# A change to a kernel

A Trainium2 kernel in Tile. Each change is traced through the code before it is run; then its result is given, and at the end why.

## The inputs

From the reference program:

~~~python
kernel_name = 'mk_gnn_resnorm_d1_gnn_r8_99b27d'
_drawn_inputs = setup_inputs
def setup_inputs(seed: int=0):
    np.random.seed(seed)
    _w = jnp.asarray
    def _rec_inputs():
        import jax
        import jax.numpy as jnp
        _gk = jax.random.key(seed)
        x = -0.0003713 + 1 * jax.random.normal(jax.random.fold_in(_gk, 1), (6250, 128), jnp.float32)
        _s = jax.random.randint(jax.random.fold_in(_gk, 2), (100000,), 0, 6250, jnp.int32)
        _d = jax.random.randint(jax.random.fold_in(_gk, 3), (100000,), 0, 6250, jnp.int32)
        _loop = jnp.arange(6250, dtype=jnp.int32)
        src = jnp.concatenate([_s, _d, _loop])
        dst = jnp.concatenate([_d, _s, _loop])
        _o = jnp.argsort(dst, stable=True)
        src = src[_o]
        dst = dst[_o]
        edge_attr_128 = 5.93493e-05 + 1.00006 * jax.random.normal(jax.random.fold_in(_gk, 11), (206250, 128), jnp.float32)
        return (x, src, dst, edge_attr_128)
    x, src, dst, edge_attr_128 = _rec_inputs()
    def _L0_gnn_setup():
        import jax, jax.numpy as jnp
        import numpy as np
        N_NODES = 12500
        N_EDGES = 75000
        HIDDEN = 128
        key = jax.random.key(seed)
        ks = jax.random.split(key, 12)
        s = 0.05
        x = jax.random.normal(ks[0], (N_NODES, HIDDEN), dtype=jnp.float32)
        edge_index = jax.random.randint(ks[1], (2, N_EDGES), 0, N_NODES, dtype=jnp.int64)
        edge_features = jax.random.normal(ks[2], (N_EDGES, HIDDEN), dtype=jnp.float32)
        global_feat = jax.random.normal(ks[3], (1, HIDDEN), dtype=jnp.float32)
        W_c = jax.random.normal(ks[4], (3 * HIDDEN, HIDDEN), dtype=jnp.float32) * s
        b_c = jnp.zeros((HIDDEN,), dtype=jnp.float32)
        W1 = jax.random.normal(ks[5], (HIDDEN, HIDDEN), dtype=jnp.float32) * s
        b1 = jnp.zeros((HIDDEN,), dtype=jnp.float32)
        W2 = jax.random.normal(ks[6], (HIDDEN, HIDDEN), dtype=jnp.float32) * s
        b2 = jnp.zeros((HIDDEN,), dtype=jnp.float32)
        W3 = jax.random.normal(ks[7], (HIDDEN, HIDDEN), dtype=jnp.float32) * s
        b3 = jnp.zeros((HIDDEN,), dtype=jnp.float32)
        return {'x': x, 'edge_index': edge_index, 'edge_features': edge_features, 'global_feat': global_feat, 'W_c': W_c, 'b_c': b_c, 'W1': W1, 'b1': b1, 'W2': W2, 'b2': b2, 'W3': W3, 'b3': b3}
    _L0_gnn_all = _L0_gnn_setup()
    _L0_gnn_in = {k: v for k, v in _L0_gnn_all.items() if k in ('global_feat', 'W_c', 'b_c', 'W1', 'b1', 'W2', 'b2', 'W3', 'b3')}
    del _L0_gnn_all
    return {'x': x, 'src': src, 'dst': dst, 'edge_attr_128': edge_attr_128, 'L0_gnn_global_feat': _L0_gnn_in['global_feat'], 'L0_gnn_W_c': _L0_gnn_in['W_c'], 'L0_gnn_b_c': _L0_gnn_in['b_c'], 'L0_gnn_W1': _L0_gnn_in['W1'], 'L0_gnn_b1': _L0_gnn_in['b1'], 'L0_gnn_W2': _L0_gnn_in['W2'], 'L0_gnn_b2': _L0_gnn_in['b2'], 'L0_gnn_W3': _L0_gnn_in['W3'], 'L0_gnn_b3': _L0_gnn_in['b3']}
def setup_inputs(seed=0):
    import zlib
    import numpy as np
    out = dict(_drawn_inputs(seed))
    spreads = {'L0_gnn_b_c': (0.0, 0.8),
     'L0_gnn_b1': (0.0, 0.8),
     'L0_gnn_b2': (0.0, 0.303),
     'L0_gnn_b3': (0.0, 0.1)}
    factors = {}
    for name, (base, spread) in spreads.items():
        noise = np.random.default_rng([zlib.crc32(name.encode()), seed]).standard_normal(out[name].shape)
        drawn = base * np.exp(spread * noise) if base else spread * noise
        out[name] = jnp.asarray(drawn.astype(out[name].dtype))
    for name, factor in factors.items():
        out[name] = (out[name] * factor).astype(out[name].dtype)
    return out
~~~

## The kernel

This version passes the check below. Parts that the changes do not touch are left out, as marked.

~~~python
from contextlib import ExitStack
import concourse.bass as bass
import concourse.tile as tile
from concourse import mybir
from concourse._compat import with_exitstack
F32 = mybir.dt.float32
BF16 = mybir.dt.bfloat16
I32 = mybir.dt.int32
I16 = mybir.dt.int16
U8 = mybir.dt.uint8
AF = mybir.ActivationFunctionType
ALU = mybir.AluOpType
DVE = mybir.EngineType.DVE
PSUM = bass.MemoryType.PSUM
P = 128
# ... lines 16 to 22 stand in the diff
QUAD = 4
PAIRS = LOAD_COLS // 2
THREE = 3
# ... lines 26 to 29 left out
CHUNK_ROWS = 1024
PLACES = 2
FILL = 4
# ... lines 33 to 43 stand in the diff
def kernel_body(
    ctx: ExitStack,
    tc: tile.TileContext,
# ... lines 47 to 59 left out
):
    nc = tc.nc
    N, D = x.shape
    E = edge_attr.shape[0]
    assert D == P and E >= P
    NB = N // BL + 1
    TB = sum(g[0] for g in GROUPS)
    NC = 2 * TB
    KB = QUAD * (NB + 1)
# ... lines 69 to 73 left out
    W = D + 1
    groups = []
    s0 = c0 = 0
    for n, (pairs, size, sub) in enumerate(GROUPS):
        c1 = TC if n == len(GROUPS) - 1 else min(TC, c0 + size)
        s1 = s0 + pairs
        rows = (c1 - c0) * P + (s1 - s0) * 2 * P
        nsc = (rows + NB * (sub * P - 1)) // (sub * P)
        groups.append((c0, c1, sub, nsc, s0, s1))
        c0, s0 = c1, s1
# ... lines 84 to 87 left out
    C_MAX = max(max(g[1] - g[0], 2 * (g[5] - g[4])) for g in groups)
    B_MAX = max(g[5] - g[4] for g in groups)
    Q_MAX = 2 * B_MAX // QUAD
    assert Q_MAX <= 128
    const = ctx.enter_context(tc.tile_pool(name="const", bufs=1))
    dram = ctx.enter_context(tc.tile_pool(name="dram", bufs=1, space=bass.MemoryType.DRAM))
# ... lines 94 to 118 left out
    z_x = dram.tile([P, N], F32, name="z_x")
    fold = const.tile([P, 2, D], F32, name="fold")
    z_bias = const.tile([P, 1], F32, name="z_bias")
# ... lines 122 to 129 left out
    def put_dma(engine, out, in_):
        ins = engine.dma_start(out, in_).ins
        if put["last"] is not None:
            tc.add_manual_dep(ins, put["last"].name, NO_SYNC, reason="one order of all transfers")
        put["last"] = ins
    def rows_dma(out, in_):
        for _ in range(2):
# ... lines 137 to 139 left out
    def sync_dma(out, in_):
        put_dma(nc.sync, out, in_)
    def node_rows_of(pool, n0, n, bufs=2):
        t = pool.tile([P, 4, D], F32, name="x_sb", bufs=bufs)
        if n // P:
            sync_dma(t[:, :n // P, :],
                             x[n0:n0 + n // P * P, :].rearrange("(b p) d -> p b d", p=P))
        if n % P:
            sync_dma(t[:n % P, n // P, :], x[n0 + n // P * P:n0 + n, :])
        return t
    with ExitStack() as phase:
        keep = phase.enter_context(tc.tile_pool(name="keep", bufs=1))
# ... lines 152 to 160 stand in the diff
        iota_ps = ps.tile([P, BL], F32, name="iota_ps")
        nc.vector.tensor_copy(iota_ps, iota_f[:, :BL])
        src_i = keep.tile([P, TC], I32, name="src_i")
# ... lines 164 to 167 left out
        pair_i = keep.tile([PN, NC], I32, name="pair_i")
# ... lines 169 to 174 left out
        same_h = keep.tile([KB, KB], BF16, name="same_h")
        earlier_h = keep.tile([KB, KB], BF16, name="earlier_h")
        minus = keep.tile([KB, KB], F32, name="minus")
# ... lines 178 to 183 left out
        def scratch(name):
            return per.tile([P, STEP * (NB + 1)], F32, name=name, bufs=1)
# ... lines 186 to 195 left out
        def node_codes(g):
            c0, c1, _, _, s0, s1 = groups[g]
            if c1 > c0:
                part, node, wrap = whole_nodes(src_i[:, c0:c1], c1 - c0)
# ... lines 200 to 211 left out
            if s1 > s0:
                a, b = 2 * s0, 2 * s1
                part, node, wrap = whole_nodes(pair_i[:, a:b], b - a)
# ... lines 215 to 221 left out
        def fill_rows(g):
            if g >= G:
                return []
            place = place_of[g]
            r0, r1 = filled_to[place], max(filled_to[place], rows_of[g])
            filled_to[place] = r1
            def one(r):
                k = min(FILL, (r1 - r) // P)
                sync_dma(
                    places[place][r:r + P * k, :].rearrange("(p k) c -> p (k c)", p=P),
                    fill[:, :k * W])
            return [lambda r=r: one(r) for r in range(r0, r1, P * FILL)]
        offs_of, pos_of, slot_of, pair_of = {}, {}, {}, {}
        def positions(g):
            c0, c1, sub, nsc, s0, s1 = groups[g]
            sc = sub * P
            steps = []
# ... lines 239 to 251 stand in the diff
                a, b = parts[k]
                n = b - a
                flat = hots_p.tile([P, NB * PART_COLS], BF16, name="ib")[:, :NB * n]
                ib = flat.rearrange("p (b g) -> p b g", b=NB)
                in_block[k] = flat, ib
# ... lines 257 to 267 stand in the diff
            def count_set(t):
                ib = pairs_in.tile([PN, STEP, NB + 1], BF16, name="pair_ib")
                in_set[t] = ib
                cols = slice(2 * s0 + t, 2 * s0 + t + STEP)
                nc.vector.tensor_tensor(
                    ib, pair_block[:, cols].unsqueeze(2).to_broadcast([PN, STEP, NB + 1]),
                    iota_ps[:PN, :NB + 1].unsqueeze(1).to_broadcast([PN, STEP, NB + 1]),
                    op=ALU.is_equal)
                small = whole(ps.tile([P, 4, P], F32, name="small", bufs=2))
                small_of[t] = small
                for q in range(per_set):
                    nc.tensor.matmul(
                        small[:KB, 500 + q:501 + q],
                        ib[:, q * QUAD:(q + 1) * QUAD].rearrange("p t b -> p (t b)"),
                        ones_h[:PN, :1], start=True, stop=True)
            def even_set(t):
                q0 = t // QUAD
                even_i = per.tile([KB, per_set], I32, name="even_i")
                small = small_of[t]
# ... lines 287 to 303 stand in the diff
                for q in range(per_set):
                    nc.tensor.matmul(
                        pr[:, q * QUAD * NB:(q + 1) * QUAD * NB], ones_h[:KB, :PN],
                        spread[:, q].rearrange("k (t b) -> k t b", b=NB + 1)[:, :, :NB],
                        start=False, stop=(q == per_set - 1))
            def slot_set(t):
                nc.vector.tensor_reduce(
                    slot_of[g][:PN, t:t + STEP],
                    small_of.pop(t)[:PN, :STEP * NB].rearrange("p (t b) -> p t b", b=NB),
                    axis=mybir.AxisListType.X, op=ALU.max)
# ... lines 314 to 330 stand in the diff
                                 start=True, stop=True)
            def all_sets3():
                got["all"] = per.tile([P, NB], F32, name="all")
                nc.vector.tensor_copy(got["all"], small_of.pop("all")[:, 256:256 + NB])
            def goals():
                small = whole(ps.tile([P, 4, P], F32, name="small", bufs=2))
                small_of["goals"] = small
                goal = per.tile([1, QUAD, NB + 1], F32, name="goal")
                nc.vector.tensor_copy(goal[:, :, :NB],
                                      got["next"][:1].unsqueeze(1).to_broadcast([1, QUAD, NB]))
                nc.vector.memset(goal[:, :, NB:], FAR)
                nc.tensor.matmul(small[:KB, :1], goal.rearrange("p t b -> p (t b)"),
                                 ones[:1, :1], start=True, stop=True)
            def goals2():
                small = small_of["goals"]
# ... lines 346 to 354 stand in the diff
                half_i = per.tile([KB, 3, Q_MAX], I32, name="half_i", bufs=1)
                jump = per.tile([KB, Q_MAX, 2, QUAD], BF16, name="jump")
                nc.vector.tensor_scalar(half_i[:, 0, :quads], by, 0.5, None, op0=ALU.mult)
                nc.vector.tensor_scalar(half_i[:, 1, :quads], half_i[:, 0, :quads], 8, None,
                                        op0=ALU.arith_shift_right)
                nc.vector.tensor_scalar(half_i[:, 2, :quads], half_i[:, 0, :quads], 255, None,
                                        op0=ALU.bitwise_and)
                for h in range(2):
                    nc.vector.tensor_tensor(
                        jump[:, :quads, h],
                        quad_of[:, h].unsqueeze(1).to_broadcast([KB, quads, QUAD]),
                        half_i[:, 1 + h, :quads].unsqueeze(2).to_broadcast([KB, quads, QUAD]),
                        op=ALU.mult)
                got["jump"] = jump
            def pair_set(t):
                q0 = t // QUAD
# ... lines 371 to 377 stand in the diff
                for q in range(per_set):
                    for h in range(2):
                        nc.tensor.matmul(small[:, q * QUAD:(q + 1) * QUAD], past[:, q],
                                         got["jump"][:, q0 + q, h], start=(h == 0), stop=(h == 1))
            def pair_set2(t):
                at = small_of.pop(("pair", t))[:, :STEP].rearrange("p (b two) -> p b two", two=2)
                for n in range(2):
                    rows = slice(64 * n, 64 * n + 64)
                    nc.vector.tensor_scalar(pair_of[g][rows, t // 2:(t + STEP) // 2],
                                            at[rows, :, n], half_p[rows], None, op0=ALU.add)
            def count2(k):
                if k == 0:
                    small = ps.tile([P, 4, P], F32, name="small", bufs=2)
                    got["sum"] = by_col(small.rearrange("p a b -> p (a b)"))
                n = parts[k][1] - parts[k][0]
                for j0 in range(0, n, POS_COLS):
                    j1 = min(n, j0 + POS_COLS)
# ... lines 395 to 397 left out
            def totals():
# ... lines 399 to 406 left out
                begin = per.tile([2, NB], BF16, name="begin")
# ... lines 408 to 412 left out
                    nc.vector.tensor_add(size_f, size_f, got["all"])
# ... lines 414 to 457 left out
            def place(k, j0, j1):
                m = j1 - j0
                pr = by_col(ps.tile([P, 4, P], F32, name="small", bufs=2)
                            .rearrange("p a b -> p (a b)"))[:, :, :m]
# ... lines 462 to 466 left out
                nc.tensor.matmul(pr, scale_h,
                                 got["begin"].unsqueeze(2).to_broadcast([2, NB, m]),
                                 start=False, stop=True)
                got[k, j0] = pr
            def place2(k, j0, j1):
                a = parts[k][0]
                m = j1 - j0
                at = by_col(scratch("first")[:, :512])[:, :, :m]
# ... lines 475 to 481 stand in the diff
                end_t = per.tile([NB, 1], F32, name="end_t")
                nc.tensor.transpose(small[:NB, 0, :], got["end"], ident)
                nc.vector.tensor_copy(end_t, small[:NB, 0, :1])
                ended = per.tile([NB, NSC_MAX], F32, name="ended")
                nc.vector.tensor_scalar(ended[:, :nsc], chunk_i[:, :nsc], end_t, None,
                                        op0=ALU.is_ge)
                offs = per.tile([1, NSC_MAX], I32, name="offs", bufs=4)
                offs_of[g] = offs
                flat = ps.tile([P, 4, P], F32, name="small", bufs=2).rearrange("p a b -> p (a b)")
                nc.tensor.matmul(flat[:1, :nsc], ones[:NB, :1], ended[:, :nsc],
                                 start=True, stop=True)
# ... lines 493 to 509 stand in the diff
                    steps.append(all_sets3)
                if k:
                    steps.append(lambda k=k: count2(k - 1))
            if parts:
                steps.append(lambda: count2(len(parts) - 1))
            elif sets:
                steps.append(all_sets3)
            steps.append(totals)
            todo = []
# ... lines 519 to 526 left out
            if parts and todo:
                steps.append(lambda: scan(0))
                steps += todo
                todo = []
# ... lines 531 to 533 left out
            todo = []
            for k, (a, b) in enumerate(parts):
                for j0 in range(0, b - a, POS_COLS):
                    j1 = min(b - a, j0 + POS_COLS)
                    if j1 == b - a and k + 1 < len(parts):
                        steps.append(lambda k=k: scan(k + 1))
                    steps.append(lambda k=k, j0=j0, j1=j1: place(k, j0, j1))
                    todo.append(lambda k=k, j0=j0, j1=j1: place2(k, j0, j1))
                    if len(todo) > 1:
                        steps.append(todo.pop(0))
            steps += todo
            steps.append(chunk_map)
            return steps
        def reduce_steps(g):
            _, _, sub, nsc, _, _ = groups[g]
# ... lines 549 to 555 stand in the diff
                chunks[i] = t
                sync_dma(
# ... lines 558 to 570 stand in the diff
                                             bias=chunks[i][:, lo + j, D:W], scale=-1.0)
                    nc.scalar.activation(hot[:, :m], hot[:, :m], AF.Relu, bias=ones[:, :1],
                                         scale=-1.0)
                    return
                nc.vector.scalar_tensor_tensor(
                    hot[:, :m], chunks[i][:, lo:lo + m, D:W].to_broadcast([P, m, BL]),
                    code_of(g), iota_ps.unsqueeze(1).to_broadcast([P, m, BL]),
# ... lines 578 to 625 stand in the diff
                    add()
            steps.append(end)
            return steps
        def node_rows():
            steps = []
            def flat():
                return ps.tile([P, 4, P], F32, name="small", bufs=2)
            def combine():
                turn = per.tile([P, 2, D], F32, name="turn", bufs=1)
# ... lines 635 to 647 left out
            def biases():
                small = flat()
                nc.tensor.matmul(small[:, 0, :1], w_sb["w1"], c_bias, start=True, stop=True)
                nc.vector.tensor_add(z_bias, small[:, 0, :1], cols[:, 1:2])
                nc.vector.tensor_scalar(neg_b2, cols[:, 2:3], -1.0, None, op0=ALU.mult)
                b2_all = per.tile([P, P], F32, name="b2_all", bufs=1)
                nc.vector.tensor_scalar(b2_all, ones, cols[:, 2:3], None, op0=ALU.mult)
                small = flat()
# ... lines 656 to 685 stand in the diff
            plain = [(g, "row", c, min(LOAD_COLS, min(b, T) - c), P)
                     for c in range(a, min(b, T), LOAD_COLS)]
            if R and b == TC:
                plain.append((g, "row", T, 1, R))
            pairs = [(g, "pair", t, min(PAIRS, s1 - t), P) for t in range(s0, s1, PAIRS)]
            mixed = sorted([((k + 0.5) / len(l), l[0][1], l[k]) for l in (plain, pairs) if l
                            for k in range(len(l))])
            pieces += [m[2] for m in mixed]
        rows_at, sets_at = {}, {}
        def load_rows(i):
            if i >= len(pieces):
                return
            g, kind, c, k, r = pieces[i]
            if kind == "pair":
                two = rows_p.tile([P, LOAD_COLS, W], F32, name="rows")
                rows_dma(two[:PN, :2 * k, :D],
                         edge_attr[:E0, :].rearrange("(p t) d -> p t d",
                                                     p=PN)[:, 2 * c:2 * (c + k), :])
                rows_at[i] = two
                return
            rows = rows_p.tile([P, LOAD_COLS, W], F32, name="rows")
            rows_at[i] = rows
            if r == P:
                rows_dma(
                    rows[:, :k, :D],
                    edge_attr[E0:E0 + P * T, :].rearrange("(p t) d -> p t d",
                                                          p=P)[:, c:c + k, :])
            else:
                rows_dma(rows[:r, 0, :D], edge_attr[E0 + P * T:, :])
        def late(i):
            return pieces[i][0] > G - len(TAIL) and pieces[i][1] == "row"
        def code_rows(i, ahead):
            if i >= len(pieces) or late(i) == ahead:
                return
            g, kind, c, k, r = pieces[i]
            if kind == "pair":
                nc.scalar.copy(rows_at[i][:PN, :2 * k, D:W],
                               pair_low[:, 2 * c:2 * (c + k)].unsqueeze(2))
                return
            copy = nc.scalar.copy if ahead else nc.gpsimd.tensor_copy
            copy(rows_at[i][:r, :k, D:W], low[:r, c:c + k].unsqueeze(2))
        def units(i):
            if i >= len(pieces) or pieces[i][1] != "pair":
                return []
            k = pieces[i][3]
            return [(i, lo, min(THREE, k - lo), n) for lo in range(0, k, THREE) for n in range(2)]
        hot_of, sorted_of = {}, {}
        def compare(unit):
            i, lo, m, n = unit
            g, _, c, _, _ = pieces[i]
            slot = slot_of[g]
            hot = sort_p.tile([P, THREE, P], F32, name="sort_hot")
            hot_of[unit] = hot
            for j in range(m):
                at = 2 * (c - groups[g][4] + lo + j) + n
                nc.scalar.activation(hot[:PN, j], by_slot[:PN], AF.Abs,
                                     bias=slot[:PN, at:at + 1], scale=-1.0)
            nc.scalar.activation(hot[:PN, :m], hot[:PN, :m], AF.Relu, bias=ones[:PN, :1],
                                 scale=-1.0)
        def gather(unit):
            i, lo, m, n = unit
            hot = hot_of.pop(unit)
            out = ps.tile([P, THREE, W], F32, name="sorted", bufs=2)
            sorted_of[unit] = out
            for j in range(m):
                nc.tensor.matmul(out[:, j, :], hot[:PN, j],
                                 rows_at[i][:PN, 2 * (lo + j) + n, :], start=True, stop=True)
        def settle(unit):
            i, lo, m, n = unit
            if i not in sets_at:
                sets_at[i] = sets_p.tile([P, PAIRS, 2, W], F32, name="pairs")
            out = sorted_of.pop(unit)
# ... lines 758 to 776 stand in the diff
                rows_at.pop(i)
                rows = sets_at.pop(i)
                dst = places[place_of[g]][:rows_of[g], :].rearrange("(n two) c -> n (two c)", two=2)
                last = rows_of[g] // 2 - 1
            else:
                rows = rows_at.pop(i)
                dst = places[place_of[g]][:rows_of[g], :]
            for j in range(k):
                if kind == "pair":
                    at = pair_of[g][:, c - groups[g][4] + j:c - groups[g][4] + j + 1]
                    s = nc.gpsimd.indirect_dma_start(
                        out=dst, out_offset=bass.IndirectOffsetOnAxis(ap=at, axis=0),
                        in_=rows[:, j].rearrange("p a b -> p (a b)"), in_offset=None,
                        bounds_check=last, oob_is_err=False)
                else:
                    at = pos_of[g][:r, c - groups[g][0] + j:c - groups[g][0] + j + 1]
                    s = nc.gpsimd.indirect_dma_start(
                        out=dst, out_offset=bass.IndirectOffsetOnAxis(ap=at, axis=0),
                        in_=rows[:r, j, :], in_offset=None)
                tc.declare_no_dep(s.ins, group="scatter",
                                  reason="no two edges of a group have one position")
                tc.add_to_no_dep_group("scatter", s.ins)
        def tables():
# ... lines 800 to 802 left out
            part = part_f[:KB]
            at = per.tile([KB, 6], F32, name="at_k", bufs=1)
# ... lines 805 to 842 left out
        with tc.manual_schedule(engines={ET.PE, ET.DVE, ET.Activation, ET.SP}):
# ... lines 844 to 851 left out
            put["todo"] = fill_rows(0)
            sync_dma(src_i[:, c1:T], by_part[:, c1:])
            sync_dma(pair_i, src[:E0].rearrange("(p t) -> p t", p=PN))
            if R:
                sync_dma(src_i[:R, T:TC], src[E0 + P * T:].rearrange("(p o) -> p o", o=1))
# ... lines 857 to 869 stand in the diff
            sync_dma(wc_sb, w_c.rearrange("(k p) d -> p k d", p=P))
            for name, w in (("w1", w1), ("w2", w2), ("w3", w3)):
                sync_dma(w_sb[name], w)
# ... lines 873 to 915 stand in the diff
    ps = ctx.enter_context(tc.tile_pool(name="ps_mlp", bufs=1, space=PSUM))
    tiles = [(n0, min(4 * P, N - n0)) for n0 in range(0, N, 4 * P)]
    order = tiles[-1:] + tiles[:-1]
    parts = [order[:4]] + [order[i:i + 3] for i in range(4, len(order), 3)]
    h1, h2, sub_z, x_of = {}, {}, {}, {}
    def blocks(w):
        return [(lo, hi, r) for lo, hi, r in ((0, w // P, P), (w // P, -(-w // P), w % P))
                if lo < hi]
    def z_of(layer, n0, w):
        z = ps.tile([P, 4 * P], F32, name="z_ps", bufs=6)
# ... lines 926 to 952 left out
    def last_layer(now, n0, w):
        mv, stats, at = now["mv"], now["stats"], now["at"]
        y_ps = ps.tile([P, 4, D], F32, name="y_ps", bufs=2)
        h = h2.pop(n0)
        for q0 in range(0, w, P):
# ... lines 958 to 961 left out
        for lo, hi, r in blocks(w):
# ... lines 963 to 972 left out
    def norm(now, last):
# ... lines 974 to 981 left out
        for _ in range(3):
# ... lines 983 to 985 left out
        if last:
            minus = work.tile([P, 16], F32, name="minus")[:, :nb]
            nc.vector.scalar_tensor_tensor(minus, mv[:, :nb, 0], -1.0, g,
                                           op0=ALU.mult, op1=ALU.mult)
        for n0, w, y, at in now["done"]:
# ... lines 991 to 1005 left out
    for n0, w in order:
        zx_of[n0] = work.tile([P, 4 * P], F32, name="zx_sb", bufs=len(tiles))
        sync_dma(zx_of[n0][:, :w], z_x[:, n0:n0 + w])
    for n0, w in order:
        x_of[n0] = node_rows_of(work, n0, w, bufs=len(tiles))
        for lo, hi, r in blocks(w):
# ... lines 1012 to 1014 left out
    with tc.manual_schedule(engines={ET.PE, ET.DVE, ET.Activation, ET.SP}):
        part_of = {t: k for k, part in enumerate(parts) for t in part}
        now = None
        z_of(1, *order[0])
        for step in range(len(order) + 2):
            first, second, third = (order[k] if 0 <= k < len(order) else None
# ... lines 1021 to 1040 left out
def kernel(**inputs):
# ... lines 1042 to 1046 left out
    for name in _INS:
        a = np.ascontiguousarray(inputs[name])
        arrays[f"in_{name}"] = a
        args.append(nc.dram_tensor(f"in_{name}", a.shape, mybir.dt.from_np(a.dtype),
                                   kind="ExternalInput").ap())
    args.append(nc.dram_tensor("out_0", inputs["x"].shape, F32, kind="ExternalOutput").ap())
# ... lines 1053 to 1056 left out
~~~

## The check

Each version is built for the chip and then run in the instruction-level simulator with its race detector on. The run must end, and the outputs must be finite and agree with the reference within bounds. A version can fail by a data race, a semaphore race, a deadlock, NaN or inf, wrong values, a read of memory that it has not written, or a refusal by the build. The simulator fills memory that was never written with NaN and refuses most reads of bytes that still belong to an earlier tile. Tile gives a tile its slot at its first write; tiles of one tag take their slots in the order in which the code first writes them, while other ready work may be reordered; a deadlock over slots is found when the kernel is built.

## Change 1, to the kernel above

~~~diff
--- before.py
+++ after.py
@@ -16,7 +16,7 @@
 BL = 2 * P
 EPS = 1e-5
 GROUPS = ((0, 60, 2), (70, 50, 2), (90, 50, 2), (130, 60, 2), (140, 90, 2), (170, 80, 2),
-          (0, 160, 2), (0, 70, 2))
+          (0, 150, 2), (0, 70, 1), (0, 27, 1))
 LOAD_COLS = 6
 PN = 104
 STEP = 20
@@ -33,11 +33,12 @@
 HALF = 4
 POS_COLS = 20
 PART_COLS = 60
-AHEAD = (0.75, 0.95, None, 0.75)
+SCATTER = 1.25
+LOADED, CODED, COMPARED, GATHERED, SETTLED = 34.0, 21.0, 17.5, 14.0, 10.5
+PREP, SUM, FILLED = 0.85, 0.97, 0.75
+NODES = (2, 6)
 SUMS = 3
-LEAD = 8
-CODED = 5
-COMPARED = 4
+ROWS = 12
 TABLES = 6
 NO_SYNC = mybir.DependencyInfo(mybir.DependencyClass.NoSync, mybir.DependencyReason.SCHED_ONLY)
 @with_exitstack
@@ -152,9 +153,9 @@
         per = phase.enter_context(tc.tile_pool(name="per", bufs=2))
         hots_p = phase.enter_context(tc.tile_pool(name="in_block", bufs=3))
         pairs_in = phase.enter_context(tc.tile_pool(name="pairs_in", bufs=2))
-        rows_p = phase.enter_context(tc.tile_pool(name="rows", bufs=LEAD + 2))
-        sets_p = phase.enter_context(tc.tile_pool(name="sets", bufs=5))
-        chunks_p = phase.enter_context(tc.tile_pool(name="chunks", bufs=4))
+        rows_p = phase.enter_context(tc.tile_pool(name="rows", bufs=ROWS))
+        sets_p = phase.enter_context(tc.tile_pool(name="sets", bufs=6))
+        chunks_p = phase.enter_context(tc.tile_pool(name="chunks", bufs=5))
         sort_p = phase.enter_context(tc.tile_pool(name="sort", bufs=5))
         hots = phase.enter_context(tc.tile_pool(name="hots", bufs=4))
         ps = phase.enter_context(tc.tile_pool(name="ps", bufs=1, space=PSUM))
@@ -239,13 +240,8 @@
             sets = range(0, 2 * (s1 - s0), STEP)
             quads = 2 * (s1 - s0) // QUAD
             per_set = STEP // QUAD
-            if sets:
-                slot_of[g] = per.tile([P, 2 * B_MAX], F32, name="slot", bufs=2)
-                pair_of[g] = per.tile([P, B_MAX], I32, name="pair", bufs=2)
             parts = [(a, min(c1, a + PART_COLS)) for a in range(c0, c1, PART_COLS)]
             in_block, so_far, got = {}, {}, {}
-            pos = per.tile([P, C_MAX], I32, name="pos", bufs=3)
-            pos_of[g] = pos
             def by_col(t):
                 return t[:, :NB * POS_COLS].rearrange("p (b g) -> p b g", b=NB)
             def count(k):
@@ -257,11 +253,17 @@
                 nc.vector.tensor_tensor(
                     ib, block[:, a:b].unsqueeze(1).to_broadcast([P, NB, n]),
                     iota_ps[:, :NB].unsqueeze(2).to_broadcast([P, NB, n]), op=ALU.is_equal)
-            evens = starts = earlier = None
-            if sets:
-                evens = per.tile([KB, Q_MAX], BF16, name="evens", bufs=2)
-                starts = per.tile([KB, Q_MAX], F32, name="starts", bufs=2)
-                earlier = per.tile([KB, Q_MAX], F32, name="earlier", bufs=1)
+            own = {}
+            def opened():
+                if parts:
+                    pos_of[g] = per.tile([P, C_MAX], I32, name="pos", bufs=3)
+                if sets:
+                    slot_of[g] = per.tile([P, 2 * B_MAX], F32, name="slot", bufs=2)
+                    pair_of[g] = per.tile([P, B_MAX], I32, name="pair", bufs=2)
+                    own["evens"] = per.tile([KB, Q_MAX], BF16, name="evens", bufs=2)
+                    own["starts"] = per.tile([KB, Q_MAX], F32, name="starts", bufs=2)
+                    own["earlier"] = per.tile([KB, Q_MAX], F32, name="earlier", bufs=1)
+            steps.append(opened)
             in_set, small_of = {}, {}
             def whole(t):
                 return t.rearrange("p a b -> p (a b)")
@@ -287,17 +289,17 @@
                 nc.vector.tensor_scalar(even_i, small[:KB, 500:500 + per_set], 1.0, None,
                                         op0=ALU.add)
                 nc.vector.tensor_scalar(even_i, even_i, 510, None, op0=ALU.bitwise_and)
-                nc.vector.tensor_copy(evens[:, q0:q0 + per_set], even_i)
+                nc.vector.tensor_copy(own["evens"][:, q0:q0 + per_set], even_i)
                 nc.tensor.matmul(small[:KB, 506:506 + per_set], lower_h,
-                                 evens[:, q0:q0 + per_set], start=True, stop=True)
+                                 own["evens"][:, q0:q0 + per_set], start=True, stop=True)
             def rank_set(t):
                 q0 = t // QUAD
                 small = small_of[t]
-                nc.vector.tensor_copy(starts[:, q0:q0 + per_set], small[:KB, 506:506 + per_set])
+                nc.vector.tensor_copy(own["starts"][:, q0:q0 + per_set], small[:KB, 506:506 + per_set])
                 spread = pairs_in.tile([KB, per_set, P], BF16, name="spread")[:, :, :KB]
                 nc.vector.tensor_tensor(
                     spread, unit_h.unsqueeze(1).to_broadcast([KB, per_set, KB]),
-                    starts[:, q0:q0 + per_set].unsqueeze(2).to_broadcast([KB, per_set, KB]),
+                    own["starts"][:, q0:q0 + per_set].unsqueeze(2).to_broadcast([KB, per_set, KB]),
                     op=ALU.mult)
                 pr = small[:PN, :STEP * NB]
                 nc.tensor.matmul(pr, rank_h, in_set.pop(t)[:, :, :NB], start=True, stop=False)
@@ -314,17 +316,17 @@
             def all_sets():
                 small = whole(ps.tile([P, 4, P], F32, name="small", bufs=2))
                 small_of["all"] = small
-                nc.tensor.matmul(small[:KB, :quads], same_h, evens[:, :quads],
+                nc.tensor.matmul(small[:KB, :quads], same_h, own["evens"][:, :quads],
                                  start=True, stop=True)
-                nc.tensor.matmul(small[:KB, 128:128 + quads], earlier_h, evens[:, :quads],
+                nc.tensor.matmul(small[:KB, 128:128 + quads], earlier_h, own["evens"][:, :quads],
                                  start=True, stop=True)
             def all_sets2():
                 small = small_of["all"]
                 total = per.tile([KB, Q_MAX], F32, name="total", bufs=1)
                 nc.vector.tensor_tensor_scan(total[:, :quads], ones[:KB, :quads],
                                              small[:KB, :quads], 0.0, op0=ALU.mult, op1=ALU.add)
-                nc.vector.tensor_sub(earlier[:, :quads], total[:, :quads], small[:KB, :quads])
-                nc.vector.tensor_add(earlier[:, :quads], earlier[:, :quads],
+                nc.vector.tensor_sub(own["earlier"][:, :quads], total[:, :quads], small[:KB, :quads])
+                nc.vector.tensor_add(own["earlier"][:, :quads], own["earlier"][:, :quads],
                                      small[:KB, 128:128 + quads])
                 nc.tensor.matmul(small[:, 256:256 + NB],
                                  total[:, quads - 1:quads].to_broadcast([KB, P]), first_of,
@@ -346,9 +348,9 @@
                 base = per.tile([KB, 1], F32, name="base")
                 nc.vector.tensor_copy(base, small[:KB, :1])
                 nc.vector.scalar_tensor_tensor(
-                    earlier[:, :quads], earlier[:, :quads], base, starts[:, :quads],
+                    own["earlier"][:, :quads], own["earlier"][:, :quads], base, own["starts"][:, :quads],
                     op0=ALU.add, op1=ALU.subtract)
-                nc.tensor.matmul(small[:KB, 128:128 + quads], minus, earlier[:, :quads],
+                nc.tensor.matmul(small[:KB, 128:128 + quads], minus, own["earlier"][:, :quads],
                                  start=True, stop=True)
             def goals3():
                 by = small_of.pop("goals")[:KB, 128:128 + quads]
@@ -371,7 +373,7 @@
                 past = pairs_in.tile([KB, per_set, P], BF16, name="spread")
                 nc.vector.tensor_tensor(
                     past, twice[:KB].unsqueeze(1).to_broadcast([KB, per_set, P]),
-                    starts[:, q0:q0 + per_set].unsqueeze(2).to_broadcast([KB, per_set, P]),
+                    own["starts"][:, q0:q0 + per_set].unsqueeze(2).to_broadcast([KB, per_set, P]),
                     op=ALU.is_ge)
                 small = whole(ps.tile([P, 4, P], F32, name="small", bufs=2))
                 small_of["pair", t] = small
@@ -475,7 +477,7 @@
                 nc.vector.tensor_mul(at, got.pop((k, j0)), in_block[k][1][:, :, j0:j1])
                 with nc.allow_low_precision("whole numbers below 2^24"):
                     nc.vector.tensor_reduce(
-                        pos[:, a - c0 + j0:a - c0 + j1], at.rearrange("p b g -> p g b"),
+                        pos_of[g][:, a - c0 + j0:a - c0 + j1], at.rearrange("p b g -> p g b"),
                         axis=mybir.AxisListType.X, op=ALU.add)
             def chunk_map():
                 small = ps.tile([P, 4, P], F32, name="small", bufs=2)
@@ -493,17 +495,19 @@
                 nc.vector.tensor_scalar(offs[:, :nsc], flat[:1, :nsc], float(NB - 1), float(BL),
                                         op0=ALU.min, op1=ALU.mult)
             for t in sets:
+                steps.append(lambda t=t: count_set(t))
                 if t:
                     steps.append(lambda t=t: rank_set(t - STEP))
-                steps.append(lambda t=t: count_set(t))
+                steps.append(lambda t=t: even_set(t))
                 if t:
                     steps.append(lambda t=t: slot_set(t - STEP))
-                steps.append(lambda t=t: even_set(t))
             if sets:
+                steps.append(lambda: None)
                 steps.append(lambda: rank_set(sets[-1]))
                 steps.append(all_sets)
                 steps.append(lambda: slot_set(sets[-1]))
                 steps.append(all_sets2)
+                steps.append(lambda: None)
             for k in range(len(parts)):
                 steps.append(lambda k=k: count(k))
                 if k == 0 and sets:
@@ -549,7 +553,9 @@
             per_load = min(8, CHUNK_ROWS // (sub * P))
             src_rows = places[place_of[g]]
             loads = [(s, min(per_load, nsc - s)) for s in range(0, nsc, per_load)]
-            chunks, hot_of = {}, {}
+            halves = [(i, lo, min(HALF, k * sub - lo)) for i, (_, k) in enumerate(loads)
+                      for lo in range(0, k * sub, HALF)]
+            chunks, hots_of = {}, {}
             def load(i):
                 s, k = loads[i]
                 t = chunks_p.tile([P, CHUNK_ROWS // P, W], F32, name="chunks")
@@ -558,13 +564,12 @@
                     t[:, :k * sub].rearrange("p (s j) c -> p s (j c)", j=sub),
                     src_rows[s * sub * P:(s + k) * sub * P, :].rearrange(
                         "(s p j) c -> p s (j c)", p=P, j=sub))
-            def match(i, lo):
-                s, k = loads[i]
-                m = min(HALF, k * sub - lo)
+            def match(n):
+                i, lo, m = halves[n]
                 hot = hots.tile([P, HALF, BL], F32, name="hot")
-                hot_of[i, lo] = hot
+                hots_of[n] = hot
                 by, of = TAIL[g - G] if g >= G - len(TAIL) else (0, 1)
-                if i % of < by:
+                if n % of < by:
                     codes = iota_f[:, int(code_of(g)):int(code_of(g)) + BL]
                     for j in range(m):
                         nc.scalar.activation(hot[:, j], codes, AF.Abs,
@@ -578,48 +583,50 @@
                     op0=ALU.subtract, op1=ALU.is_equal)
             at_of = {}
             pending = []
-            def product(i, q):
-                k = loads[i][1]
-                t = chunks[i]
-                part = ps.tile([P, 2, BL], F32, name="part", bufs=SUMS)
-                for s in range(q, min(k, q + 2)):
-                    for j in range(sub):
-                        nc.tensor.matmul(part[:, s - q, :], t[:, s * sub + j, :D],
-                                         hot_of[i, (s * sub + j) // HALF * HALF][
-                                             :, (s * sub + j) % HALF],
-                                         start=(j == 0), stop=(j == sub - 1))
-                if q + 2 >= k:
+            def product(n):
+                i, lo, m = halves[n]
+                t, hot = chunks[i], hots_of.pop(n)
+                for q in range(lo // sub, (lo + m) // sub, 2):
+                    part = ps.tile([P, 2, BL], F32, name="part", bufs=SUMS)
+                    to = min((lo + m) // sub, q + 2)
+                    for s in range(q, to):
+                        for j in range(sub):
+                            nc.tensor.matmul(part[:, s - q, :], t[:, s * sub + j, :D],
+                                             hot[:, s * sub + j - lo],
+                                             start=(j == 0), stop=(j == sub - 1))
+                    pending.append((i, q, to, part))
+                    while len(pending) > SUMS - 1:
+                        add()
+                if n + 1 == len(halves) or halves[n + 1][0] != i:
                     del chunks[i]
-                    for lo in range(0, k * sub, HALF):
-                        del hot_of[i, lo]
-                pending.append((i, q, part))
             def add():
-                i, q, part = pending.pop(0)
+                i, q, to, part = pending.pop(0)
                 s0, k = loads[i]
                 if q == 0:
                     _, at_of[i] = nc.values_load_multi_w_load_instructions(
                         offs_of[g][:, s0:s0 + k], engines=[DVE], min_val=0,
                         max_val=(NB - 1) * BL,
                         skip_runtime_bounds_check_because="it is held under the last block")
-                for s in range(q, min(k, q + 2)):
+                for s in range(q, to):
                     here = sums_t[:, bass.ds(at_of[i][s], BL)]
                     nc.vector.tensor_add(here, here, part[:, s - q, :])
-                if q + 2 >= k:
+                if to == k:
                     del at_of[i]
             steps = []
-            n = len(loads)
-            for i in range(min(2, n)):
-                steps.append(lambda i=i: load(i))
-            for i in range(n):
-                def one(i=i):
-                    if i + 2 < n:
-                        load(i + 2)
-                    for lo in range(0, loads[i][1] * sub, HALF):
-                        match(i, lo)
-                    for q in range(0, loads[i][1], 2):
-                        product(i, q)
-                        while len(pending) > SUMS - 1:
-                            add()
+            ahead = 3
+            def begin():
+                for i in range(min(ahead, len(loads))):
+                    load(i)
+                match(0)
+            steps.append(begin)
+            for n in range(len(halves)):
+                def one(n=n):
+                    i, lo, _ = halves[n]
+                    if lo == 0 and i + ahead < len(loads):
+                        load(i + ahead)
+                    if n + 1 < len(halves):
+                        match(n + 1)
+                    product(n)
                 steps.append(one)
             def end():
                 while pending:
@@ -656,30 +663,53 @@
                 nc.tensor.matmul(small[:, 0, :], ones[:1, :], b3_row, start=True, stop=False)
                 nc.tensor.matmul(small[:, 0, :], b2_all, w_sb["w3"], start=False, stop=True)
                 nc.vector.tensor_copy(b3_all, small[:, 0, :])
-            x_ts = {}
+            of = {}
+            blocks_at = list(range(0, -(-N // P), 4))
+            def span(b0):
+                return b0 * P, min(N, (b0 + 4) * P)
+            def fetch(b0):
+                n0, n1 = span(b0)
+                of[b0] = node_rows_of(per, n0, n1 - n0)
             def turn(b0):
-                n0, n1 = b0 * P, min(N, (b0 + 4) * P)
-                x_sb = node_rows_of(per, n0, n1 - n0)
                 turned = flat()
-                for b in range(b0, -(-n1 // P)):
+                x_sb = of.pop(b0)
+                for b in range(b0, -(-span(b0)[1] // P)):
                     r = min(P, N - b * P)
                     nc.tensor.transpose(turned[:, b - b0, :r], x_sb[:r, b - b0, :], ident[:r, :r])
-                x_ts[b0] = per.tile([P, 4 * P], F32, name="x_t", bufs=1)
-                nc.vector.tensor_copy(x_ts[b0][:, :n1 - n0],
-                                      turned.rearrange("p b n -> p (b n)")[:, :n1 - n0])
+                of["turn", b0] = turned
+            def turn2(b0):
+                n0, n1 = span(b0)
+                x_t = per.tile([P, 4 * P], F32, name="x_t", bufs=1)
+                nc.vector.tensor_copy(x_t[:, :n1 - n0], of.pop(("turn", b0)).rearrange(
+                    "p b n -> p (b n)")[:, :n1 - n0])
+                of["x", b0] = x_t
             def first(b0):
-                n0, n1 = b0 * P, min(N, (b0 + 4) * P)
+                n0, n1 = span(b0)
                 z_ps = flat().rearrange("p b n -> p (b n)")
-                nc.tensor.matmul(z_ps[:, :n1 - n0], fold[:, 0, :], x_ts.pop(b0)[:, :n1 - n0],
+                nc.tensor.matmul(z_ps[:, :n1 - n0], fold[:, 0, :], of.pop(("x", b0))[:, :n1 - n0],
                                  start=True, stop=True)
+                of["z", b0] = z_ps
+            def first2(b0):
+                n0, n1 = span(b0)
                 z_sb = per.tile([P, 4 * P], F32, name="z_sb", bufs=1)
-                nc.vector.tensor_scalar(z_sb[:, :n1 - n0], z_ps[:, :n1 - n0], z_bias, None,
-                                        op0=ALU.add)
-                sync_dma(z_x[:, n0:n1], z_sb[:, :n1 - n0])
-            steps += [combine, biases]
-            for b0 in range(0, -(-N // P), 4):
-                steps.append(lambda b0=b0: turn(b0))
-                steps.append(lambda b0=b0: first(b0))
+                nc.vector.tensor_scalar(z_sb[:, :n1 - n0], of.pop(("z", b0))[:, :n1 - n0], z_bias,
+                                        None, op0=ALU.add)
+                of["out", b0] = z_sb
+            def store(b0):
+                n0, n1 = span(b0)
+                sync_dma(z_x[:, n0:n1], of.pop(("out", b0))[:, :n1 - n0])
+            steps += [combine, lambda: fetch(0), biases]
+            for k, b0 in enumerate(blocks_at):
+                def one(k=k, b0=b0):
+                    if k:
+                        store(blocks_at[k - 1])
+                    if k + 1 < len(blocks_at):
+                        fetch(blocks_at[k + 1])
+                    turn(b0)
+                steps.append(one)
+                for step in (turn2, first, first2):
+                    steps.append(lambda step=step, b0=b0: step(b0))
+            steps.append(lambda: store(blocks_at[-1]))
             return steps
         pieces = []
         for g, (a, b, _, _, s0, s1) in enumerate(groups):
@@ -758,19 +788,6 @@
             for h in range(2):
                 nc.scalar.copy(sets_at[i][64 * n:64 * n + 64, lo:lo + m, h, :],
                                out[64 * h:64 * h + 64, :m, :])
-        def sort_steps(i):
-            first, second, third = (units(i + COMPARED - k) for k in range(3))
-            steps = []
-            for u in range(max(len(first), len(second), len(third))):
-                def one(u=u):
-                    if u < len(third):
-                        settle(third[u])
-                    if u < len(second):
-                        gather(second[u])
-                    if u < len(first):
-                        compare(first[u])
-                steps.append(one)
-            return steps
         def scatter_rows(i):
             g, kind, c, k, r = pieces[i]
             if kind == "pair":
@@ -857,13 +874,20 @@
             nc.gpsimd.iota(chunk_i, pattern=[[1, NSC_MAX]], base=0, channel_multiplier=0,
                            allow_small_or_imprecise_dtypes=True)
             nc.gpsimd.memset(sums_t, 0.0)
-            for i in range(LEAD):
-                load_rows(i)
+            begins = []
+            now = 0.0
+            for _, _, _, k, _ in pieces:
+                begins.append(now)
+                now += SCATTER * k
+            for i, t in enumerate(begins):
+                if t < LOADED:
+                    load_rows(i)
             while put["todo"]:
                 put["todo"].pop(0)()
             node_codes(0)
-            for i in range(CODED):
-                code_rows(i, True)
+            for i, t in enumerate(begins):
+                if t < CODED:
+                    code_rows(i, True)
             for step in positions(0):
                 step()
             tables()
@@ -873,43 +897,47 @@
             for i, v in enumerate((b_c, b1, b2, global_feat.rearrange("o d -> (o d)"))):
                 sync_dma(cols[:, i:i + 1], v.rearrange("(p o) -> p o", o=1))
             sync_dma(b3_row, b3.rearrange("(o d) -> o d", o=1))
-            i = 0
             assert G > 6
-            nodes = []
+            events = []
+            def when(t, step):
+                events.append((t, len(events), step))
+            def over(steps, t0, t1):
+                for k, step in enumerate(steps):
+                    when(t0 + (k + 0.5) / len(steps) * (t1 - t0), step)
+            for i, t in enumerate(begins):
+                if t >= LOADED:
+                    when(t - LOADED, lambda i=i: load_rows(i))
+                if t >= CODED:
+                    when(t - CODED, lambda i=i: code_rows(i, True))
+                mine = units(i)
+                for u, unit in enumerate(mine):
+                    late_by = SCATTER * pieces[i][3] * u / len(mine)
+                    when(t - COMPARED + late_by, lambda unit=unit: compare(unit))
+                    when(t - GATHERED + late_by, lambda unit=unit: gather(unit))
+                    when(t - SETTLED + late_by, lambda unit=unit: settle(unit))
+                when(t, lambda i=i: (code_rows(i, False), scatter_rows(i)))
+            nodes, held = node_rows(), 0
             for g in range(G):
                 mine = [q for q in range(len(pieces)) if pieces[q][0] == g]
+                t0 = begins[mine[0]]
+                t1 = begins[mine[-1]] + SCATTER * pieces[mine[-1]][3]
                 prep = []
                 for k in range(g + 1 + (g > SOONER), min(G, g + 2 + (g >= SOONER))):
                     prep += [lambda k=k: node_codes(k)] + positions(k)
-                sums = reduce_steps(g - 1) if g else []
-                if g == 3:
-                    nodes = node_rows()
-                other = nodes[:-(-len(nodes) // (6 - g))] if 3 <= g < 6 else []
-                if 3 <= g < 6:
-                    nodes = nodes[len(other):]
-                filled = fill_rows(g + 1)
-                done = [0, 0, 0, 0]
-                for q in mine:
-                    load_rows(i + LEAD)
-                    code_rows(i + CODED, True)
-                    code_rows(i, False)
-                    scatter_rows(i)
-                    now = [sort_steps(i)]
-                    i += 1
-                    for w, todo in enumerate((prep, sums, other, filled)):
-                        share = (q - mine[0] + 1) / len(mine)
-                        if w == 2:
-                            share = (share - 0.8) / 0.15
-                        else:
-                            share = share / AHEAD[w]
-                        share = max(0.0, min(1.0, share))
-                        upto = int(round(len(todo) * share))
-                        now.append(todo[done[w]:upto])
-                        done[w] = upto
-                    for _, _, step in sorted(
-                            (((k + 0.5) / len(part), w, step) for w, part in enumerate(now)
-                             for k, step in enumerate(part)), key=lambda t: t[:2]):
-                        step()
+                if NODES[0] <= g < NODES[1]:
+                    upto = len(nodes) * (g + 1 - NODES[0]) // (NODES[1] - NODES[0])
+                    part = nodes[held:upto]
+                    held = upto
+                    middle = t0 + PREP * (t1 - t0)
+                    over(part, middle, t1)
+                    over(prep, t0, middle)
+                else:
+                    over(prep, t0, t0 + PREP * (t1 - t0))
+                if g:
+                    over(reduce_steps(g - 1), t0, t0 + SUM * (t1 - t0))
+                over(fill_rows(g + 1), t0, t0 + FILLED * (t1 - t0))
+            for _, _, step in sorted(events, key=lambda e: e[:2]):
+                step()
             for step in reduce_steps(G - 1):
                 step()
     work = ctx.enter_context(tc.tile_pool(name="work", bufs=1))
~~~

### Trace

1. The hunks in order.
 - `GROUPS`: last two entries become `(0, 150, 2), (0, 70, 1), (0, 27, 1)`, so G goes from 8 to 9.
 - Constants: `AHEAD`, `LEAD` and old `CODED`/`COMPARED` go; a time scale, `NODES = (2, 6)` and `ROWS = 12` come.
 - Pools: rows 10 to 12 slots, sets 5 to 6, chunks 4 to 5.
 - `positions`: `pos`, `slot`, `pair`, `evens`, `starts`, `earlier` are made in a step `opened`.
 - Set steps: `count_set(t)` moves ahead of `rank_set(t - STEP)`; empty steps added. Tag `small` (PSUM, bufs=2).
 - `reduce_steps`: works per half; tags `chunks`, `hot`, `part`.
 - `node_rows`: `turn`/`first` split into `fetch`, `turn`, `turn2`, `first`, `first2`, `store`; tags `small`, `x_sb`, `x_t`, `z_sb`.
 - `sort_steps` removed; load, code, compare, gather, settle, scatter become timed events, sorted, under `manual_schedule`.

2. Group sizes. TB = 600, NC = 1200, E0 = 104·1200 = 124800. The remaining 81450 edges give T = 636, R = 42, TC = 637. The column sizes 60+50+50+60+90+80+150+70+27 sum to 637, so every column is covered. NB = 6250//256 + 1 = 25. Group 7: nsc = (8960 + 25·127)//128 = 94. Group 8: (3456 + 3175)//128 = 51. How `code_of`, `place_of` and `TAIL` treat a ninth group is left out.

3. Does the new reduction lose a product? With sub = 2, a half has m = 4 and `range(lo // 2, (lo + 4) // 2, 2)` gives one `part`. With sub = 1, m = 4 gives two. Group 8's last load has k = 3: q = 0 with to = 2, then q = 2 with to = 3 = k, where `if to == k` drops `at_of`. Group 7's last load has k = 6: halves of 4 and 2. All chunks are summed. Live `part` tiles: two pending plus one being written, 3 = `SUMS`, and `add()` runs before the next. Chunks: i to i+3 live, 4 of 5. Hots: n and n+1, 2 of 4. These fit.

4. Are slots and positions traced before use? Group 0 spans 10 pieces · 7.5 = 75. `positions(1)` spreads over 0 to 63.75, and the first compare of group 1 comes at 75 − 17.5 = 57.5, about 90% through. The slot steps lie in the first half of the list, so they come first. `pair_of` is complete by 63.75, before scatter at 75. `code_rows` at 75 − 21 follows `node_codes(1)`, which is the first prep step. No early read appears here.

5. The set steps and tag `small`, two slots. Order: `count_set(0)`, `even_set(0)`, `count_set(20)`, `rank_set(0)`, `even_set(20)`, `slot_set(0)`, `count_set(40)`. `small_of[0]` lives until `slot_set(0)` pops and reads it; `count_set(20)` first writes a second tile before that. Two tiles are live together, exactly the bufs=2. At the end, `all_sets` takes its tile beside the last set's, again two. Alone, this fits with no spare. PSUM has room for no more: `iota_ps` 1, `small` 2, `part` 3, `sorted` 2 make 8 banks, and the Trainium skill's PSUM page gives 8 per partition.

6. Can `node_rows` hold a `small` while that runs? `turn` writes `turned` and its reader is `turn2`, a separate step; `first` writes `z_ps` and its reader is `first2`. Each therefore holds one `small` between steps. Within a group, `over(part, middle, t1)` follows `over(prep, t0, middle)`, so they do not mix there. The group boundary needs its own count.

7. List length: `steps += [combine, lambda: fetch(0), biases]` gives 3. `blocks_at` is range(0, 49, 4), 13 blocks of 4 steps, 52. The final store makes 56. The split `upto = len(nodes) * (g + 1 - NODES[0]) // 4` gives 14, 28, 42, 56 for g = 2, 3, 4, 5. Block k occupies indices 3+4k (`turn`), 4+4k (`turn2`), 5+4k (`first`), 6+4k (`first2`).
 - Index 13 is 5+4·2: `first` of block 2. Its `first2`, index 14, falls in group 3.
 - Index 27 is 3+4·6: `turn` of block 6; its `turn2` falls in group 4.
 - Index 41 is 5+4·9: `first` again; its `first2` falls in group 5.
 All three cuts separate a writer of `small` from its only reader.

8. What lies between? Group 2's last node step is just before t1. Group 3's node steps start after its `middle`, 85% in. Between them run group 3's prep steps. For g = 3, whatever the hidden `SOONER` is, the range contains k = 4 or k = 5, and both groups have pairs (140 and 170), so 14 or 17 sets run.

9. Run it. `z_ps` of block 2 occupies one `small` slot. `count_set(0)` takes the other. `count_set(20)`'s first matmul needs a slot: one is freed by `first2` (DVE), traced after all of the prep; the other by `slot_set(0)` (DVE), traced after `even_set(20)`. `even_set(20)` reads what `count_set(20)` writes, and `rank_set(0)`'s matmuls, which `slot_set(0)` reads, stand behind `count_set(20)` on PE. Could the scheduler reorder past it? `with tc.manual_schedule(engines={ET.PE, ET.DVE, ET.Activation, ET.SP})` names both engines, so the code's order is kept. The cycle is closed: PE waits for DVE, DVE waits for PE.

10. Did the removed code have this? There `first` contained the DVE reader of `z_ps` and `turn` contained the copy of `turned`; no `small` crossed a step, so any cut was harmless.

11. Other places. Rows, sets and chunks add 2·3104 + 3104 + 4128 = 13440 bytes per partition; the total cannot be formed from the printed lines. `offs` holds g−1 to g+2, 4 of 4. `x_sb` holds two, of bufs=2, with the older popped by `turn` before the next fetch. `pos` holds three of three.

12. Ranking. The slot cycle in step 9 is certain on every schedule that keeps the written order, and it is met when the kernel is built, before any value is computed. A refusal for SBUF space is possible but unsupported by a total. The forecast is a deadlock over the two `small` slots in group 3.

Verdict before the run: it deadlocks (chance of passing: 5 in 100).

### Result

The version deadlocked.

~~~text
DeadlockException: Deadlock detected!
Tile small_5912 (needed by I-5913, InstMatmult from kernel.py::281) is waiting for a slot of tag 'small' (without tag= or offset=, a tile's tag is its name) of pool 'ps' (bufs=2); all of that tag's slots are held by small_5751, small_5841.
Tile chunks_6132 (needed by I-6133, InstDMACopy from kernel.py::132) is waiting for a slot of tag 'chunks' (without tag= or offset=, a tile's tag is its name) of pool 'chunks' (bufs=5); all of that tag's slots are held by chunks_5805, chunks_5807, chunks_5851, chunks_5953, chunks_6048.
If the tiles on a line above must be live at the same time, raise bufs= for their tag or give some of them another tag.
  line 1081, in kernel: with tile.TileContext(nc) as tc:
~~~

## Trying a fix

Steps 7 to 9 found it: small_5912 is needed by I-5913 at line 281, the matmul of count_set, while small_5751 and small_5841 hold both slots. chunks_6132 waits behind the stalled PE. Each early cut must fall between two node blocks, not inside one.

~~~diff
--- before.py
+++ after.py
@@ -927,4 +927,6 @@
                 if NODES[0] <= g < NODES[1]:
                     upto = len(nodes) * (g + 1 - NODES[0]) // (NODES[1] - NODES[0])
+                    if upto < len(nodes):
+                        upto -= (upto - 3) % 4
                     part = nodes[held:upto]
                     held = upto
~~~

The cuts 14, 28 and 42 become 11, 27 and 39, each just before a turn; 56 stays, so the last store is kept. No small tile then crosses a group. The x_sb and z_sb tiles that cross have no other user. The two sorted slots, where units crowd at group boundaries, need at most four of the five sort_hot tiles, so they should drain. The left-out handling of a ninth group, and an SBUF total, remain unknown. Chance of passing: 70 in 100.

The patched version passed the check.

The run confirms that aligned cuts remove the deadlock. The patch cures the fault for the check and was not run on a chip. The chunks wait vanished with `chunks_p` unchanged. It gives up the even shares: 14 steps each become 11, 16, 12 and 17. The cause's "must fall between two node blocks" is too strict: between `turn2` and `first` no `small` is held either. Joining each writer to its reader is another place to mend.

## Why change 1 failed

The rule: when a fixed order puts work that needs every slot of a tag at once between the write of a tile of that tag and its last reader, and that reader stands behind this work on its own engine, the order cannot be met. The two slots come from `bufs=2` in the code and from the message, the fixed order from `manual_schedule`. Before the change, each `small` of `turn` and `first` was written and read inside one step, so no cut could part them.

On a chip. The build stops while the instructions are being ordered, so no program exists and nothing reaches a chip.

The trace in hindsight. Steps 5 to 9 decided it, and the cycle they trace holds. Step 8's "14 or 17 sets" misses one case: with `SOONER` equal to 3 the range holds both k = 4 and k = 5, so 31 sets run. The cycle is the same. That the holder comes from the group 2 boundary is likely, since the message names no group. Step 4's "first half of the list", and the `offs` and `pos` counts of step 11, rest on left-out lines, among them `SOONER`. The patched version settles the SBUF space doubt of step 11, as it keeps the larger pools.

To carry over. When a step that writes and reads a tile is split in two and the step list is shared out over phases in a fixed order, compute every cut index and check that no cut falls between writer and reader, where the work in between needs every slot of the tile's tag at once.
